# A change to a kernel

A Trainium2 kernel in Tile for eight cores. Each change is traced through the code before it is run; then its result is given, and at the end why.

## The inputs

From the reference program:

~~~python
kernel_name = 'mk_adaln_d1_jaxref_r4_faec64'
~~~

The reference program's inputs, by name, type and shape, before any split over the cores:

~~~text
L0_attn_x: bfloat16 [4, 1024, 1024]
L0_attn_wq_w: bfloat16 [1024, 1024]
L0_attn_wq_b: bfloat16 [1024]
L0_attn_wk_w: bfloat16 [1024, 256]
L0_attn_wk_b: bfloat16 [256]
L0_attn_wv_w: bfloat16 [1024, 256]
L0_attn_wv_b: bfloat16 [256]
L0_attn_wo_w: bfloat16 [1024, 1024]
L0_attn_wo_b: bfloat16 [1024]
L0_ffn_router_w: bfloat16 [4, 1024]
L0_ffn_A: bfloat16 [4, 16, 1024]
L0_ffn_B: bfloat16 [4, 1024, 16]
L0_c: bfloat16 [4, 1024]
L0_wmod: bfloat16 [1024, 6144]
~~~

## The kernel

This version passes the check below. Lines that stand in the diff are not repeated here, as marked.

~~~python
import contextlib
import math
import numpy as np
import concourse.bass as bass
import concourse.tile as tile
from concourse import mybir
from concourse.libnrt import PhysicalAddress, get_dma_mask_from_physical, logical_to_physical_core_id
F32 = mybir.dt.float32
F16 = mybir.dt.float16
BF16 = mybir.dt.bfloat16
ALU = mybir.AluOpType
AF = mybir.ActivationFunctionType
AX = mybir.AxisListType
PSUM = bass.MemoryType.PSUM
EXP_SHIFT = -72.0
CHUNKS = [(0, 256), (256, 128), (384, 128)]
ENGINES_SAME, ENGINES_CROSS = 16, 8
SYNC_DEP = mybir.DependencyInfo(mybir.DependencyClass.Sync, mybir.DependencyReason.DATA)
def input_shard_spec():
    return {"L0_attn_x": (("core_a", "core_b"), "hbm", None)}
def _peer(arm, rank):
    phys = logical_to_physical_core_id(arm.logical - arm.logical % 8 + rank, arm.node_id_4)
    me = int(arm) % 128
    pa = PhysicalAddress.from_phys(phys, node_id=arm.node_id_4)
    mask = get_dma_mask_from_physical(me, phys)
# ... lines 26 to 51 stand in the diff
    wq, wk, wv, wo = (ins["L0_attn_w%s_w" % k] for k in "qkvo")
    bq, bk, bv, bo = (ins["L0_attn_w%s_b" % k] for k in "qkvo")
    router, A, B = ins["L0_ffn_router_w"], ins["L0_ffn_A"], ins["L0_ffn_B"]
    out = outs[0][:, :, :].rearrange("b s d -> (b s) d")
    groups = [list(range(8))]
    pool_only = [mybir.EngineType.Pool]
    in_order = {mybir.EngineType.PE, mybir.EngineType.Activation, mybir.EngineType.DVE}
    pid = nc.partition_id()
    batch = pid // 2
    def after(inst, *earlier):
        for e in earlier:
            tc.add_manual_dep(inst.ins, e.ins.name, SYNC_DEP, reason="keeps the DMA queues free for the exchange")
    with (
        tc.sbuf_pool(name="cst", bufs=1) as cst,
        tc.sbuf_pool(name="wrk", bufs=2) as wrk,
        tc.sbuf_pool(name="ppool", bufs=10) as ppool,
        tc.tile_pool(name="psS", bufs=3, space=PSUM) as psS,
        tc.tile_pool(name="psO", bufs=1, space=PSUM) as psO,
        tc.tile_pool(name="psM", bufs=1, space=PSUM) as psM,
        tc.tile_pool(name="dram", bufs=1, space=bass.MemoryType.DRAM) as dram,
        contextlib.ExitStack() as stack,
    ):
        nc.scalar.preload_act_table_set("natural_log_exp_and_others")
        csb = cst.tile([32, 128], BF16, name="csb")
        nc.sync.dma_start(csb[:], cin[:, :].rearrange("b (c p) -> (b c) p", p=128))
        ident_d = nc.inline_tensor(np.eye(128, dtype=np.float32))
        identf = cst.tile([128, 128], F32, name="identf")
        nc.scalar.dma_start(identf[:], ident_d[:])
        xs = cst.tile([128, 4, 1024], BF16, name="xs")
        xrows = x[0].rearrange("(t p) d -> p t d", p=128)
        wmA = cst.tile([128, 8, 256], BF16, name="wmA")
        wmB = cst.tile([128, 8, 512], BF16, name="wmB")
        wmv = wmod[:, :].rearrange("(c p) n -> p c n", p=128)
        for t in range(2):
            nc.sync.dma_start(xs[:, t], xrows[:, t])
        nc.sync.dma_start(wmA[:], wmv[:, :, bass.ds(pid * 256, 256)])
        for t in range(2, 4):
            nc.sync.dma_start(xs[:, t], xrows[:, t])
        wks = cst.tile([128, 8, 256], BF16, name="wks")
# ... lines 91 to 109 stand in the diff
        V = [[cst.tile([128, 4, 4, 33], F16, name="V%d%d" % (k, i)) for i in range(2)] for k in range(2)]
        land = dram.tile([3, 8, 128, 1024], BF16, name="land")
        last = cst.tile([128, 2, 8, 512], BF16, name="last")
        cc = stack.enter_context(tc.collective(
            replica_groups=groups, sems=11,
# ... lines 115 to 131 stand in the diff
            mps = psM.tile([128, nb, 4], F32, tag="m", name="mps")
            for c in range(8):
                for j in range(nb):
                    nc.tensor.matmul(
# ... lines 136 to 219 stand in the diff
                for c in range(8):
                    nc.tensor.matmul(
# ... lines 222 to 242 stand in the diff
            wov = wo[:, :].rearrange("(cc j f d) n -> j d cc f n", cc=2, j=4, f=4)
            for j in range(4):
                for i in range(2):
                    after(nc.sync.dma_start(wos[32 * j : 32 * j + 32, 4 * i : 4 * i + 4], wov[j, :, i]), evacs["v1"])
            after(nc.sync.dma_start(arows[0:64, :], A[:, :, :].rearrange("e r d -> (e r) d")), evacs["v1"])
# ... lines 248 to 256 stand in the diff
        ARM = cst.tile([128, 8, 68], F16, name="ARM")
        abias = cst.tile([128, 68], F32, name="abias")
        bg = cst.tile([128, 8, 64], F16, name="bg")
        BG = cst.tile([64, 1024], F16, name="BG")
        gah = cst.tile([128, 8], F16, name="gah")
# ... lines 262 to 271 stand in the diff
                nc.vector.tensor_scalar_add(sgn[:], sgn[:], -1.0)
                nc.vector.tensor_mul(g_, g_, sgn[:])
# ... lines 274 to 291 stand in the diff
                for k in range(4):
                    c = hf * 4 + k
                    nc.tensor.transpose(ps[:, k], arows[:, c * 128 : (c + 1) * 128], identb[0:68, 0:68])
                nc.vector.tensor_copy(ART[:, hf * 4 : hf * 4 + 4], ps[:])
# ... lines 296 to 400 stand in the diff
                cols = slice(nh * 512, (nh + 1) * 512)
# ... lines 402 to 443 stand in the diff
            top = wrk.tile([128, 8], F32, name="top", tag="top")
# ... lines 445 to 452 stand in the diff
                gt[:].rearrange("p e o -> p (e o)"), ml[:, 64:68], top[:, 1:2], ex[:], ALU.is_ge, ALU.mult, accum_out=gs[:]
            )
            nc.vector.reciprocal(gs[:], gs[:])
            mg = wrk.tile([128, 4, 16], F16, name="mg", tag="mg")
# ... lines 457 to 468 stand in the diff
                nc.tensor.matmul(ps[:], mgT[:], BG[:, cols], start=True, stop=True)
# ... lines 470 to 476 stand in the diff
        def send(t, nh):
            cols = slice(0, 1024) if nh is None else slice(nh * 512, (nh + 1) * 512)
            sem = s_y[t + (nh or 0)]
            whole = land[t] if nh is None else last[:, nh]
            for arm in tc.SwitchCoreId(pool_only):
                rank = arm.logical % 8
                if rank == 0:
                    cc.wait_inc(sem, 3 * ENGINES_SAME + 4 * ENGINES_CROSS, acquire=[whole])
                else:
                    to, n = _peer(arm, 0)
                    assert n == (ENGINES_SAME if rank < 4 else ENGINES_CROSS)
                    dst = land[t, rank] if nh is None else last[:, nh, rank]
                    cc.remote_dma(dst, ysb[:, t, cols], remote_sem=sem, **to)
            with tc.If(pid == 0):
                nc.sync.dma_start(ov[t, :, 0, cols], ysb[:, t, cols])
                if nh is None:
                    nc.sync.dma_start(ov[t, :, 1:8], land[t, 1:8].rearrange("r p d -> p r d"))
                else:
                    nc.sync.dma_start(ov[t, :, 1:4, cols], last[:, nh, 1:4])
# ... lines 496 to 516 stand in the diff
~~~

## The check

Each version is built for the chip and then run in the instruction-level simulator with its race detector on. The run must end, and the outputs must be finite and agree with the reference within bounds. A version can fail by a data race, a semaphore race, a deadlock, NaN or inf, wrong values, a read of memory that it has not written, or a refusal by the build. The simulator fills memory that was never written with NaN and refuses most reads of bytes that still belong to an earlier tile. Tile gives a tile its slot at its first write; tiles of one tag take their slots in the order in which the code first writes them, while other ready work may be reordered; a deadlock over slots is found when the kernel is built. The race detector takes semaphore waits and drains, with what follows from them, as order. Queue order serves between TensorE's matmuls and transposes, except in the row-tile case below; on another engine it does not order a compute instruction's write after an earlier compute instruction's read, whatever the distance. It also counts as data races, when nothing orders them, two engines on one PSUM bank and 32-partition quadrant, reads included; two matmuls from different row tiles of one tiling mode into one bank and quadrant; and two Pool instructions in which different Q7 cores both read or both write the same 16 partitions, the cores being counted from each operand's start partition. A wait on an engine's compute instruction covers its earlier compute instructions. Most reads of SBUF or PSUM bytes last written under another tensor's name are refused, padding included.

## Change 1, to the kernel above

~~~diff
--- before.py
+++ after.py
@@ -26,26 +26,48 @@
     return {"pid": pa.pnc, "routing_id": pa.rid, "dma_engine_mask": mask}, bin(mask).count("1")
 class Jobs:
     def __init__(self):
-        self.queue, self.credit = [], 0.0
-    def add(self, name, gen):
-        self.queue.append((name, gen))
-    def step(self):
-        name, gen = self.queue[0]
+        self.queue, self.now, self.credit = [], 0, 0.0
+    def add(self, name, gen, behind=None):
+        self.queue.append([name, gen, 0, behind])
+    def ready(self, job):
+        return job[2] <= self.now and not any(j[0] == job[3] for j in self.queue)
+    def advance(self, job):
         try:
-            return next(gen)
+            size, wait, held = next(job[1])
         except StopIteration:
-            self.queue.pop(0)
-            return 0.0
+            self.queue.remove(job)
+            return 0.0, False
+        job[2] = self.now + wait
+        if held:
+            self.queue.remove(job)
+            self.queue.insert(0, job)
+            job[2] = self.now
+        self.held = held
+        return size, held
+    held = False
     def spend(self, credit):
-        self.credit = min(self.credit + credit, 2 * credit)
-        while self.queue and self.credit > 0:
-            self.credit -= self.step()
+        self.now += 1
+        self.credit = min(self.credit, 0.0) + credit
+        while self.credit > 0:
+            job = next((j for j in self.queue if self.ready(j)), None)
+            if job is None:
+                return
+            was_held = self.held
+            size, held = self.advance(job)
+            self.credit -= size
+            if was_held and not held:
+                self.credit = min(self.credit, 0.0)
     def finish(self, name):
-        while any(n == name for n, _ in self.queue):
-            self.step()
+        while any(j[0] == name for j in self.queue):
+            job = self.queue[0] if self.held else next(j for j in self.queue if j[0] == name)
+            self.advance(job)
     def drain(self):
         while self.queue:
-            self.step()
+            self.now += 1
+            for job in list(self.queue):
+                if job in self.queue and self.ready(job):
+                    while self.advance(job)[1]:
+                        pass
 def kernel(tc, ins, outs):
     nc = tc.nc
     x, wmod, cin = ins["L0_attn_x"], ins["L0_wmod"], ins["L0_c"]
@@ -91,19 +113,13 @@
         nc.sync.dma_start(wks[:], wk[:, :].rearrange("(c p) n -> p c n", p=128))
         brow = cst.tile([10, 128], BF16, name="brow")
         for i in range(2):
-            nc.scalar.dma_start(
+            nc.gpsimd.dma_start(
                 brow[4 * i : 4 * i + 4, :].rearrange("g (j d) -> g j d", j=4),
                 bq[512 * i : 512 * i + 512].rearrange("(j f d) -> f j d", j=4, f=4),
             )
-        nc.scalar.dma_start(brow[8:10, :], bk[:].rearrange("(g p) -> g p", p=128))
+        nc.gpsimd.dma_start(brow[8:10, :], bk[:].rearrange("(g p) -> g p", p=128))
         bvb = cst.tile([128, 256], BF16, name="bvb")
-        nc.scalar.dma_start(bvb[:], bv[:].unsqueeze(0).to_broadcast([128, 256]))
-        ident = cst.tile([128, 128], F16, name="ident")
-        nc.vector.tensor_copy(ident[:], identf[:])
-        identb = cst.tile([128, 128], BF16, name="identb")
-        nc.vector.tensor_copy(identb[:], identf[:])
-        epsv = cst.tile([128, 1], F32, name="epsv")
-        nc.vector.memset(epsv[:], 1e-5)
+        nc.gpsimd.dma_start(bvb[:], bv[:].unsqueeze(0).to_broadcast([128, 256]))
         mallA = cst.tile([128, 8, 8], F32, name="mallA")
         mallB = cst.tile([128, 8, 16], F32, name="mallB")
         KT = [cst.tile([128, 2, 512], F16, name="KT%d" % k) for k in range(2)]
@@ -115,17 +131,23 @@
             shared_outs=[mallA[:], mallB[:], KT[1][:], V[1][0][:], V[1][1][:], land[:], last[:]],
         ))
         s_mod, s_k, s_v, s_y = cc.sems[0:2], cc.sems[2:4], cc.sems[4:6], cc.sems[6:11]
+        stack.enter_context(tc.manual_schedule(engines=in_order))
+        epsv = cst.tile([128, 1], F32, name="epsv")
+        nc.vector.memset(epsv[:], 1e-5)
         sil = cst.tile([32, 128], F32, name="sil")
         nc.vector.tensor_scalar(sil[:], csb[:], -80.0, -1.0, ALU.max, ALU.mult)
         nc.scalar.activation(sil[:], sil[:], AF.Exp)
-        nc.vector.tensor_scalar_add(sil[:], sil[:], 1.0)
-        nc.vector.reciprocal(sil[:], sil[:])
+        nc.scalar.activation(sil[:], sil[:], AF.Ln, bias=1.0)
+        nc.scalar.activation(sil[:], sil[:], AF.Exp, scale=-1.0)
+        ident = cst.tile([128, 128], F16, name="ident")
+        nc.vector.tensor_copy(ident[:], identf[:])
+        identb = cst.tile([128, 128], BF16, name="identb")
+        nc.vector.tensor_copy(identb[:], identf[:])
         silh = cst.tile([32, 128], F16, name="silh")
         nc.vector.tensor_mul(silh[:], sil[:], csb[:])
         tp = psM.tile([128, 32], F16, tag="m", name="tp")
         nc.tensor.transpose(tp[:], silh[:], ident[0:32, 0:32])
         silT = cst.tile([128, 4, 8], F16, name="silT")
-        nc.vector.tensor_copy(silT[:].rearrange("p b c -> p (b c)"), tp[:])
         modA = cst.tile([128, 16], F32, name="modA")
         modB = cst.tile([128, 32], F32, name="modB")
         def modulation(wm, nb, mall, sem, mod):
@@ -136,84 +158,118 @@
                         mps[:, j, :], wm[:, c, j * 128 : (j + 1) * 128], silT[:, :, c],
                         start=(c == 0 and j == 0), stop=(c == 7 and j == nb - 1),
                     )
+            yield
             mloc = cst.tile([128, nb * 4], F32, name="mloc%d" % nb)
-            copy = nc.vector.tensor_copy(mloc[:], mps[:].rearrange("p j b -> p (j b)"))
+            evacs["mod%d" % nb] = nc.vector.tensor_copy(mloc[:], mps[:].rearrange("p j b -> p (j b)"))
             inc = cc.remote_dma_broadcast_einops(mall[:], mloc[:], remote_sem=sem, repeat="R p f -> S p R f")
             cc.wait_inc(sem, inc, acquire=[mall[:]])
-            return copy
-        def pick_batch(mall, mod):
+            yield
             nc.vector.tensor_copy(
                 mod[:], mall[:].rearrange("p r (j b) -> p (r j) b", b=4)[:, :, bass.ds(batch, 1)].rearrange("p n b -> p (n b)")
             )
-        gate1 = modulation(wmA, 2, mallA, s_mod[0], modA)
-        pick_batch(mallA, modA)
+            yield
+        evacs = {}
         sa, ca = modA[:, 0:8], modA[:, 8:16]
         ga, sb, cb, gb = (modB[:, 8 * v : 8 * v + 8] for v in range(4))
-        nc.vector.tensor_scalar_add(ca, ca, 1.0)
-        wqs = cst.tile([128, 8, 1024], BF16, name="wqs")
-        wqv = wq[:, :].rearrange("(c p) n -> p c n", p=128)
-        wvs = cst.tile([128, 8, 256], BF16, name="wvs")
-        after(nc.sync.dma_start(wqs[:, :, 0:512], wqv[:, :, 0:512]), gate1)
-        after(nc.sync.dma_start(wvs[:], wv[:, :].rearrange("(c p) n -> p c n", p=128)), gate1)
-        def layernorm(src, dst):
-            st = wrk.tile([128, 2, 6], F32, name="st", tag="st")
-            nc.vector.bn_stats(st[:, 0], src[:, 0:512])
-            nc.vector.bn_stats(st[:, 1], src[:, 512:1024])
-            mv = wrk.tile([128, 2], F32, name="mv", tag="mv")
-            nc.vector.bn_aggr(mv[:], st[:].rearrange("p a b -> p (a b)"))
-            lnv = wrk.tile([128, 1], F32, name="lnv", tag="lnv")
-            nc.scalar.activation(lnv[:], mv[:, 1:2], AF.Ln, bias=epsv[:])
-            rstd = wrk.tile([128, 1], F32, name="rstd", tag="rstd")
-            nc.scalar.activation(rstd[:], lnv[:], AF.Exp, scale=-0.5)
-            nc.vector.tensor_scalar(dst, src, mv[:, 0:1], rstd[:], ALU.subtract, ALU.mult)
+        first_mod = modulation(wmA, 2, mallA, s_mod[0], modA)
         hT = cst.tile([128, 8, 512], F16, name="hT")
         xh = cst.tile([128, 4, 1024], F16, name="xh", tag="xh_osb")
         tps = [psS.tile([128, 4, 512], F16, tag="s", name="tps%d" % k) for k in range(2)]
         warm = psO.tile([128, 512], F32, tag="o", name="warm")
-        for t in range(4):
-            layernorm(xs[:, t], xh[:, t])
-            for k in range(5):
+        stats = [cst.tile([128, 12], F32, name="st%d" % t) for t in range(4)]
+        mvs = [cst.tile([128, 4], F32, name="mv%d" % t) for t in range(4)]
+        def ln_stats(t):
+            nc.vector.bn_stats(stats[t][:, 0:6], xs[:, t, 0:512])
+            nc.vector.bn_stats(stats[t][:, 6:12], xs[:, t, 512:1024])
+            nc.vector.bn_aggr(mvs[t][:, 0:2], stats[t][:])
+            nc.scalar.activation(mvs[t][:, 2:3], mvs[t][:, 1:2], AF.Ln, bias=epsv[:])
+            nc.scalar.activation(mvs[t][:, 2:3], mvs[t][:, 2:3], AF.Exp, scale=-0.5)
+        def ln_apply(t, on_act):
+            mean, rstd, nmr = mvs[t][:, 0:1], mvs[t][:, 2:3], mvs[t][:, 3:4]
+            if on_act:
+                nc.vector.scalar_tensor_tensor(nmr, mean, -1.0, rstd, ALU.mult, ALU.mult)
+                nc.scalar.activation(xh[:, t], xs[:, t], AF.Identity, bias=nmr, scale=rstd)
+            else:
+                nc.vector.tensor_scalar(xh[:, t], xs[:, t], mean, rstd, ALU.subtract, ALU.mult)
+        def turn(t):
+            for c in range(8):
+                nc.tensor.transpose(tps[c // 4][:, c % 4, t * 128 : (t + 1) * 128], xh[:, t, c * 128 : (c + 1) * 128], ident[:])
+        def warm_up(t, n):
+            for k in range(n):
                 nc.tensor.matmul(warm[:], identb[:], xs[:, t, 0:512], start=True, stop=True)
-            for c in range(8):
-                nc.tensor.transpose(tps[c // 4][:, c % 4, t * 128 : (t + 1) * 128], xh[:, t, c * 128 : (c + 1) * 128], ident[:])
+        bps = psM.tile([128, 10], BF16, tag="m", name="bps")
+        bcol = cst.tile([128, 10], F32, name="bcol")
+        ln_stats(0)
+        nc.vector.tensor_copy(silT[:].rearrange("p b c -> p (b c)"), tp[:])
+        warm_up(0, 5)
+        ln_stats(1)
+        ln_apply(0, True)
+        turn(0)
+        next(first_mod)
+        ln_apply(1, True)
+        ln_stats(2)
+        next(first_mod)
+        turn(1)
+        ln_stats(3)
+        ln_apply(2, True)
+        warm_up(1, 2)
+        nc.tensor.transpose(bps[:], brow[:], identb[0:10, 0:10])
+        nc.vector.tensor_copy(bcol[:], bps[:])
+        ln_apply(3, False)
+        turn(2)
+        warm_up(2, 2)
+        turn(3)
+        next(first_mod)
+        nc.vector.tensor_scalar_add(ca, ca, 1.0)
         for c in range(8):
             src = tps[c // 4][:, c % 4]
-            if c % 2 == 0:
+            if c not in (1, 3, 6):
                 nc.vector.tensor_scalar(hT[:, c], src, ca[:, c : c + 1], sa[:, c : c + 1], ALU.mult, ALU.add)
             else:
                 nc.scalar.activation(hT[:, c], src, AF.Identity, bias=sa[:, c : c + 1], scale=ca[:, c : c + 1])
-        bps = psM.tile([128, 10], BF16, tag="m", name="bps")
-        nc.tensor.transpose(bps[:], brow[:], identb[0:10, 0:10])
-        bcol = cst.tile([128, 10], F32, name="bcol")
-        nc.vector.tensor_copy(bcol[:], bps[:])
+        wqs = cst.tile([128, 8, 1024], BF16, name="wqs")
+        wqv = wq[:, :].rearrange("(c p) n -> p c n", p=128)
+        wvs = cst.tile([128, 8, 256], BF16, name="wvs")
+        after(nc.sync.dma_start(wqs[:, :, 0:512], wqv[:, :, 0:512]), evacs["mod2"])
+        after(nc.sync.dma_start(wvs[:], wv[:, :].rearrange("(c p) n -> p c n", p=128)), evacs["mod2"])
         for i in range(2):
             nc.gpsimd.memset(V[0][i][:, :, :, 32:33], 1.0)
         QT = cst.tile([128, 8, 512], F16, name="QT")
         wqg = wqs[:].rearrange("p c (i j f d) -> p c i f j d", i=2, j=4, f=4)
         wqp = cst.tile([128, 8, 8, 128], BF16, name="wqp")
-        evacs = {}
         def send_pair(dst, src, sem):
             for arm in tc.SwitchCoreId(pool_only):
                 to, n = _peer(arm, (arm.logical % 8) ^ 1)
                 assert n == ENGINES_SAME
                 cc.remote_dma(dst, src, remote_sem=sem, **to)
             cc.wait_inc(sem, ENGINES_SAME, acquire=[dst])
+        def pieces(c):
+            return c in (2, 5)
         def k_proj(i, pool, tag):
             ps = pool.tile([128, 512], F32, tag=tag, name="kps")
             for c in range(8):
                 nc.tensor.matmul(ps[:], wks[:, c, i * 128 : (i + 1) * 128], hT[:, c], start=(c == 0), stop=(c == 7))
-                if c % 2:
-                    yield 2.0
-            evacs["k%d" % i] = nc.vector.tensor_scalar_add(KT[0][:, i], ps[:], bcol[:, 8 + i : 9 + i])
+                if pieces(c):
+                    yield 3.0, 0, True
+            for h in range(2):
+                evacs["k%d" % i] = nc.vector.tensor_scalar_add(
+                    KT[0][:, i, 256 * h : 256 * h + 256], ps[:, 256 * h : 256 * h + 256], bcol[:, 8 + i : 9 + i]
+                )
             send_pair(KT[1][:, i], KT[0][:, i], s_k[i])
+            yield 2.0, 0, False
+        def q_order(g):
+            nc.vector.tensor_copy(wqp[:, g].rearrange("p c (j d) -> p c j d", d=32), wqg[:, :, g // 4, g % 4])
         def q_proj(g, pool, tag):
-            nc.vector.tensor_copy(wqp[:, g].rearrange("p c (j d) -> p c j d", d=32), wqg[:, :, g // 4, g % 4])
+            if g:
+                q_order(g)
             ps = pool.tile([128, 512], F32, tag=tag, name="qps")
             for c in range(8):
                 nc.tensor.matmul(ps[:], wqp[:, g, c], hT[:, c], start=(c == 0), stop=(c == 7))
-                if c % 2:
-                    yield 2.0
-            nc.vector.tensor_scalar_add(QT[:, g], ps[:], bcol[:, g : g + 1])
+                if pieces(c):
+                    yield 3.0, 0, True
+            for h in range(2):
+                nc.vector.tensor_scalar_add(QT[:, g, 256 * h : 256 * h + 256], ps[:, 256 * h : 256 * h + 256], bcol[:, g : g + 1])
+            yield 2.0, 0, False
         def v_proj(i, pool, tag):
             ps = pool.tile([128, 4, 4, 32], F32, tag=tag, name="vps")
             for t in range(4):
@@ -222,21 +278,26 @@
                         ps[:, t].rearrange("p j d -> p (j d)"), hT[:, c, t * 128 : (t + 1) * 128], wvs[:, c, i * 128 : (i + 1) * 128],
                         start=(c == 0), stop=(c == 7),
                     )
-                yield 2.0
+                if t < 3:
+                    yield 2.0, 0, True
             evacs["v%d" % i] = nc.vector.tensor_add(
                 V[0][i][:, :, :, 0:32], ps[:],
                 bvb[:, i * 128 : (i + 1) * 128].rearrange("p (j d) -> p j d", d=32).unsqueeze(1).to_broadcast([128, 4, 4, 32]),
             )
             send_pair(V[1][i][:], V[0][i][:], s_v[i])
-        for gen in (k_proj(0, psS, "s"), q_proj(0, psM, "m"), v_proj(0, psS, "s")):
+            yield 2.0, 0, False
+        q_order(0)
+        for gen in (k_proj(0, psS, "s"), q_proj(0, psM, "m")):
             for _ in gen:
                 pass
-        after(nc.sync.dma_start(wqs[:, :, 512:1024], wqv[:, :, 512:1024]), evacs["v0"])
-        after(nc.sync.dma_start(wmB[:], wmv[:, :, bass.ds(2048 + pid * 512, 512)]), evacs["v0"])
         wos = cst.tile([128, 8, 1024], BF16, name="wos")
         arows = cst.tile([68, 1024], BF16, name="arows")
         bsb = cst.tile([128, 8, 4, 16], BF16, name="bsb")
         bob = cst.tile([128, 1024], BF16, name="bob")
+        def middle_loads():
+            after(nc.sync.dma_start(wqs[:, :, 512:1024], wqv[:, :, 512:1024]), evacs["v0"])
+            after(nc.sync.dma_start(wmB[:], wmv[:, :, bass.ds(2048 + pid * 512, 512)]), evacs["v0"])
+            yield 0.0, 0, False
         def late_loads():
             first = nc.sync.dma_start(bob[:], bo[:].unsqueeze(0).to_broadcast([128, 1024]))
             after(first, evacs["v1"])
@@ -248,9 +309,9 @@
             after(nc.sync.dma_start(arows[64:68, :], router[:, :]), evacs["v1"])
             for e in range(4):
                 after(nc.sync.dma_start(bsb[:, :, e], B[e].rearrange("(c p) r -> p c r", p=128)), evacs["v1"])
-            yield 0.0
+            yield 0.0, 0, False
         wog = wos[:].bitcast(F16)
-        gabc = cst.tile([128, 1024], F32, name="gabc")
+        gabc = cst.tile([128, 1024], F16, name="gabc")
         gw = cst.tile([128, 1024], F32, name="gw")
         xb3 = cst.tile([128, 1024], F32, name="xb3")
         ART = cst.tile([128, 8, 68], F16, name="ART")
@@ -262,10 +323,11 @@
         sbh = cst.tile([128, 8], F16, name="sbh")
         sgn = cst.tile([128, 8], F32, name="sgn")
         def second_modulation():
-            modulation(wmB, 4, mallB, s_mod[1], modB)
-            yield 1.0
-        def gates():
-            pick_batch(mallB, modB)
+            mod = modulation(wmB, 4, mallB, s_mod[1], modB)
+            next(mod)
+            next(mod)
+            yield 2.0, 4, False
+            next(mod)
             nc.vector.tensor_scalar_add(cb, cb, 1.0)
             for g_ in (ga, gb):
                 nc.vector.tensor_scalar(sgn[:], g_, 0.0, 2.0, ALU.is_ge, ALU.mult)
@@ -274,18 +336,20 @@
                 nc.vector.scalar_tensor_tensor(g_, g_, 0.25, sgn[:], ALU.max, ALU.mult)
             nc.vector.tensor_copy(gah[:], ga)
             nc.vector.tensor_copy(sbh[:], sb)
-            yield 1.0
+            yield 1.0, 1, False
+        def gates():
             for hf in range(2):
                 ps = psM.tile([128, 512], F32, tag="m", name="gps")
                 for k in range(4):
                     c = hf * 4 + k
                     nc.tensor.matmul(ps[:, k * 128 : (k + 1) * 128], gah[:, c : c + 1].to_broadcast([128, 128]), ident[:], start=True, stop=True)
                 nc.vector.tensor_copy(gabc[:, hf * 512 : (hf + 1) * 512], ps[:])
-                yield 1.0
-            for c in range(8):
-                nc.gpsimd.tensor_mul(wog[:, c], wos[:, c], gabc[:])
+                yield 1.0, 1, False
             nc.gpsimd.tensor_mul(gw[:], bob[:], gabc[:])
             nc.gpsimd.tensor_add(xb3[:], xs[:, 3], gw[:])
+            for c in range(8):
+                nc.vector.tensor_mul(wog[:, c], wos[:, c], gabc[:])
+                yield 0.5, 1, False
         def ffn_weights():
             for hf in range(2):
                 ps = psM.tile([128, 4, 68], BF16, tag="m", name="aps")
@@ -296,105 +360,84 @@
                 for k in range(4):
                     c = hf * 4 + k
                     nc.vector.tensor_scalar_mul(ARM[:, c], ART[:, c], cb[:, c : c + 1])
-                yield 1.0
+                yield 1.0, 1, False
             ps = psM.tile([128, 68], F32, tag="m", name="abps")
             for c in range(8):
                 nc.tensor.matmul(ps[:], sbh[:, c : c + 1].to_broadcast([128, 128]), ART[:, c], start=(c == 0), stop=(c == 7))
             nc.vector.tensor_copy(abias[:], ps[:])
-            yield 1.0
+            yield 1.0, 1, False
             for c in range(8):
                 nc.vector.tensor_scalar(bg[:, c], bsb[:, c].rearrange("p e r -> p (e r)"), gb[:, c : c + 1], 4.0, ALU.mult, ALU.mult)
-            yield 1.0
+            yield 1.0, 1, False
             ps = psM.tile([64, 8, 128], F16, tag="m", name="bgps")
             for c in range(8):
                 nc.tensor.transpose(ps[:, c], bg[:, c], ident[:])
             nc.vector.tensor_copy(BG[:], ps[:].rearrange("p c q -> p (c q)"))
-            yield 2.0
+            yield 2.0, 1, False
         scale = 1.0 / math.sqrt(32.0)
         osb = cst.tile([128, 4, 1024], F16, name="osb", tag="xh_osb")
-        def attention(q0, nq, jobs, credit, own_first):
+        ptiles, otile = {}, {}
+        def scores(ch, g, kg):
+            q0, nq = CHUNKS[ch]
+            kpu = 512 // nq
+            sp = [psS.tile([128, 2, kpu, nq], F32, tag="s", name="sp%d" % hp) for hp in range(2)]
+            for kk in range(kpu):
+                for j in range(4):
+                    kt = kg * kpu + kk
+                    nc.tensor.matmul(
+                        sp[j // 2][:, j % 2, kk, :],
+                        KT[kt // 4][32 * j : 32 * j + 32, g // 4, kt % 4 * 128 : (kt % 4 + 1) * 128],
+                        QT[32 * j : 32 * j + 32, g, q0 : q0 + nq],
+                        start=True, stop=True,
+                    )
+            for hp in range(2):
+                pt = ppool.tile([128, 2, kpu, nq], BF16, tag="p", name="pt")
+                nc.scalar.activation(pt[:], sp[hp][:], AF.Exp, bias=EXP_SHIFT, scale=scale)
+                ptiles[ch, g, kg, hp] = pt
+        def pv(ch, g, kg):
+            q0, nq = CHUNKS[ch]
             nqt, kpu = nq // 128, 512 // nq
-            per_g = 8 // kpu
-            pairs = [(g, kg) for g in range(8) for kg in range(per_g)]
-            score_order = list(pairs)
-            if own_first:
-                h = per_g // 2
-                own = [(g, kg) for g in range(2) for kg in range(h)]
-                peer = [(g, kg) for g in range(2) for kg in range(h, per_g)]
-                score_order = own + peer + pairs[2 * per_g :]
-            pv_order = list(pairs)
-            ptiles, otile, done = {}, {}, set()
-            def scores(pr, hp):
-                g, kg = pr
-                sp = psS.tile([128, 2, kpu, nq], F32, tag="s", name="sp")
+            last_kg = 8 // kpu - 1
+            if kg == 0:
+                otile[0] = psO.tile([128, nqt, 4, 33], F32, tag="o", name="ot")
+            ot = otile[0]
+            for hp in range(2):
+                pt = ptiles.pop((ch, g, kg, hp))
                 for kk in range(kpu):
+                    kt = kg * kpu + kk
                     for j2 in range(2):
                         j = hp * 2 + j2
-                        kt = kg * kpu + kk
-                        nc.tensor.matmul(
-                            sp[:, j2, kk, :],
-                            KT[kt // 4][32 * j : 32 * j + 32, g // 4, kt % 4 * 128 : (kt % 4 + 1) * 128],
-                            QT[32 * j : 32 * j + 32, g, q0 : q0 + nq],
-                            start=True, stop=True,
-                        )
-                pt = ppool.tile([128, 2, kpu, nq], BF16, tag="p", name="pt")
-                nc.scalar.activation(pt[:], sp[:], AF.Exp, bias=EXP_SHIFT, scale=scale)
-                ptiles[pr, hp] = pt
-            def pv(pr):
-                g, kg = pr
-                if kg == 0:
-                    otile[g] = psO.tile([128, nqt, 4, 33], F32, tag="o", name="ot")
-                ot = otile[g]
-                for hp in range(2):
-                    pt = ptiles.pop((pr, hp))
-                    for kk in range(kpu):
-                        kt = kg * kpu + kk
-                        for j2 in range(2):
-                            j = hp * 2 + j2
-                            for t in range(nqt):
-                                nc.tensor.matmul(
-                                    ot[:, t, j, :], pt[:, j2, kk, t * 128 : (t + 1) * 128], V[kt // 4][g // 4][:, kt % 4, j, :],
-                                    start=(kg == 0 and hp == 0 and kk == 0 and j2 == 0 and t == 0),
-                                    stop=(kg == per_g - 1 and hp == 1 and kk == kpu - 1 and j2 == 1 and t == nqt - 1),
-                                )
-                if kg == per_g - 1:
-                    rl = wrk.tile([128, nqt, 4, 1], F32, name="rl", tag="rl")
-                    nc.vector.reciprocal(rl[:], ot[:, :, :, 32:33])
-                    t0 = q0 // 128
-                    nc.vector.tensor_mul(
-                        osb[:, t0 : t0 + nqt, g * 128 : (g + 1) * 128].rearrange("p t (j d) -> p t j d", d=32),
-                        ot[:, :, :, 0:32], rl[:].to_broadcast([128, nqt, 4, 32]),
-                    )
-            for pr in score_order:
-                jobs.finish("q%d" % pr[0])
-                if pr[0] >= 4:
-                    jobs.finish("v1")
-                scores(pr, 0)
-                scores(pr, 1)
-                jobs.spend(credit)
-                for _ in range(2):
-                    if pv_order and pv_order[0] in done:
-                        pv(pv_order.pop(0))
-                done.add(pr)
-            while pv_order:
-                pv(pv_order.pop(0))
+                        for t in range(nqt):
+                            nc.tensor.matmul(
+                                ot[:, t, j, :], pt[:, j2, kk, t * 128 : (t + 1) * 128], V[kt // 4][g // 4][:, kt % 4, j, :],
+                                start=(kg == 0 and hp == 0 and kk == 0 and j2 == 0 and t == 0),
+                                stop=(kg == last_kg and hp == 1 and kk == kpu - 1 and j2 == 1 and t == nqt - 1),
+                            )
+            if kg == last_kg:
+                rl = wrk.tile([128, nqt, 4, 1], F32, name="rl", tag="rl")
+                nc.vector.reciprocal(rl[:], ot[:, :, :, 32:33])
+                t0 = q0 // 128
+                nc.vector.tensor_mul(
+                    osb[:, t0 : t0 + nqt, g * 128 : (g + 1) * 128].rearrange("p t (j d) -> p t j d", d=32),
+                    ot[:, :, :, 0:32], rl[:].to_broadcast([128, nqt, 4, 32]),
+                )
+                if g == 7:
+                    for t in range(t0, t0 + nqt):
+                        jobs.add("tail%d" % t, tail(t), "tail%d" % (t - 2))
         ysb = cst.tile([128, 4, 1024], BF16, name="ysb")
         def tail(t):
             final = t == 3
             pool, tag = (psS, "s") if final else (psM, "m")
             ps = pool.tile([128, 8, 128], F16, tag=tag, name="otp")
             oT = wrk.tile([128, 8, 128], F16, name="oT", tag="oT")
-            for hf in range(2):
-                for c in range(4 * hf, 4 * hf + 4):
-                    nc.tensor.transpose(ps[:, c], osb[:, t, c * 128 : (c + 1) * 128], ident[:])
-                if not final:
-                    yield 1.0
-                if final and hf == 0:
-                    nc.scalar.copy(oT[:, 0:4], ps[:, 0:4])
-                elif final:
-                    nc.vector.tensor_copy(oT[:, 4:8], ps[:, 4:8])
-            if not final:
+            for c in range(8):
+                nc.tensor.transpose(ps[:, c], osb[:, t, c * 128 : (c + 1) * 128], ident[:])
+            if final:
+                nc.scalar.copy(oT[:, 0:4], ps[:, 0:4])
+                nc.vector.tensor_copy(oT[:, 4:8], ps[:, 4:8])
+            else:
                 nc.vector.tensor_copy(oT[:], ps[:])
+            yield 2.0, 1, False
             x1 = wrk.tile([128, 1024], F32, name="x1", tag="x1")
             st = wrk.tile([128, 2, 6], F32, name="st2", tag="st2")
             for nh in range(2):
@@ -402,42 +445,43 @@
                 ps = pool.tile([128, 512], F32, tag=tag, name="wops")
                 for c in range(8):
                     nc.tensor.matmul(ps[:], oT[:, c], wog[:, c, cols], start=(c == 0), stop=(c == 7))
-                    if c % 2:
-                        yield 2.0
+                    if pieces(c):
+                        yield 3.0, 0, True
                 if final:
                     nc.vector.tensor_add(x1[:, cols], ps[:], xb3[:, cols])
+                    nc.vector.bn_stats(st[:, nh], x1[:, cols])
                 else:
                     nc.vector.tensor_add(x1[:, cols], ps[:], gw[:, cols])
                     nc.gpsimd.tensor_add(x1[:, cols], x1[:, cols], xs[:, t, cols])
-                nc.vector.bn_stats(st[:, nh], x1[:, cols])
+                yield 2.0, 1 + 2 * nh, False
+            if not final:
+                for nh in range(2):
+                    nc.vector.bn_stats(st[:, nh], x1[:, nh * 512 : (nh + 1) * 512])
             mv = wrk.tile([128, 2], F32, name="mv2", tag="mv2")
             nc.vector.bn_aggr(mv[:], st[:].rearrange("p a b -> p (a b)"))
-            lnv = wrk.tile([128, 1], F32, name="lnv2", tag="lnv2")
-            nc.scalar.activation(lnv[:], mv[:, 1:2], AF.Ln, bias=epsv[:])
+            yield 0.0, 1, False
             rstd = wrk.tile([128, 1], F32, name="rstd2", tag="rstd2")
-            nc.scalar.activation(rstd[:], lnv[:], AF.Exp, scale=-0.5)
+            nc.scalar.activation(rstd[:], mv[:, 1:2], AF.Ln, bias=epsv[:])
+            nc.scalar.activation(rstd[:], rstd[:], AF.Exp, scale=-0.5)
+            yield 0.0, 1, False
             xh2 = wrk.tile([128, 1024], F16, name="xh2", tag="xh2")
             for nh in range(2):
                 cols = slice(nh * 512, (nh + 1) * 512)
                 nc.vector.tensor_scalar(xh2[:, cols], x1[:, cols], mv[:, 0:1], rstd[:], ALU.subtract, ALU.mult)
-            yield 1.0
+            yield 0.0, 1, False
             ps = pool.tile([128, 8, 128], F16, tag=tag, name="htp")
             hT2 = wrk.tile([128, 8, 128], F16, name="hT2", tag="hT2")
-            for hf in range(2):
-                for c in range(4 * hf, 4 * hf + 4):
-                    nc.tensor.transpose(ps[:, c], xh2[:, c * 128 : (c + 1) * 128], ident[:])
-                if not final:
-                    yield 1.0
-                if final and hf == 0:
-                    nc.scalar.copy(hT2[:, 0:4], ps[:, 0:4])
-                elif final:
-                    nc.vector.tensor_copy(hT2[:, 4:8], ps[:, 4:8])
-            if not final:
+            for c in range(8):
+                nc.tensor.transpose(ps[:, c], xh2[:, c * 128 : (c + 1) * 128], ident[:])
+            if final:
+                nc.scalar.copy(hT2[:, 0:4], ps[:, 0:4])
+                nc.vector.tensor_copy(hT2[:, 4:8], ps[:, 4:8])
+            else:
                 nc.vector.tensor_copy(hT2[:], ps[:])
+            yield 2.0, 1, False
             ps = pool.tile([128, 68], F32, tag=tag, name="mips")
             for c in range(8):
                 nc.tensor.matmul(ps[:], hT2[:, c], ARM[:, c], start=(c == 0), stop=(c == 7))
-            yield 1.0
             ml = wrk.tile([128, 72], F32, name="ml", tag="ml")
             nc.vector.memset(ml[:, 68:72], -3.0e38)
             nc.vector.tensor_add(ml[:, 0:68], ps[:], abias[:])
@@ -445,8 +489,10 @@
             nc.vector.max(top[:], ml[:, 64:72])
             nm = wrk.tile([128, 1], F32, name="nm", tag="nm")
             nc.vector.tensor_scalar_mul(nm[:], top[:, 0:1], -1.0)
+            yield 2.0, 1, False
             ex = wrk.tile([128, 4], F32, name="ex", tag="ex")
             nc.scalar.activation(ex[:], ml[:, 64:68], AF.Exp, bias=nm[:])
+            yield 0.0, 1, False
             gt = wrk.tile([128, 4, 1], F32, name="gt", tag="gt")
             gs = wrk.tile([128, 1], F32, name="gs", tag="gs")
             nc.vector.scalar_tensor_tensor(
@@ -457,12 +503,12 @@
             nc.vector.scalar_tensor_tensor(
                 mg[:], ml[:, 0:64].rearrange("p (e r) -> p e r", r=16), gs[:], gt[:].to_broadcast([128, 4, 16]), ALU.mult, ALU.mult
             )
-            yield 1.0
+            yield 0.0, 1, False
             ps = pool.tile([64, 128], F16, tag=tag, name="mgps")
             nc.tensor.transpose(ps[:], mg[:].rearrange("p e r -> p (e r)"), ident[:])
             mgT = wrk.tile([64, 128], F16, name="mgT", tag="mgT")
             nc.vector.tensor_copy(mgT[:], ps[:])
-            yield 1.0
+            yield 1.0, 1, False
             for nh in range(2):
                 cols = slice(nh * 512, (nh + 1) * 512)
                 ps = pool.tile([128, 512], F32, tag=tag, name="dps")
@@ -470,7 +516,7 @@
                 nc.vector.tensor_add(ysb[:, t, cols], ps[:], x1[:, cols])
                 if final:
                     send(t, nh)
-                yield 1.0
+                yield 1.0, 1, False
             if not final:
                 send(t, None)
         ov = out.rearrange("(r t p) d -> t p r d", t=4, p=128)
@@ -496,21 +542,41 @@
                     nc.scalar.dma_start(ov[t, :, 4:8, cols], last[:, nh, 4:8])
         jobs = Jobs()
         jobs.add("q1", q_proj(1, psM, "m"))
-        jobs.add("q2", q_proj(2, psM, "m"))
+        jobs.add("v0", v_proj(0, psM, "m"))
+        jobs.add("middle", middle_loads())
+        for g in (2, 3):
+            jobs.add("q%d" % g, q_proj(g, psM, "m"))
         jobs.add("k1", k_proj(1, psM, "m"))
         jobs.add("v1", v_proj(1, psM, "m"))
         jobs.add("late", late_loads())
-        jobs.add("q3", q_proj(3, psM, "m"))
         jobs.add("q4", q_proj(4, psM, "m"))
         jobs.add("mod", second_modulation())
-        jobs.add("q5", q_proj(5, psM, "m"))
-        jobs.add("q6", q_proj(6, psM, "m"))
+        for g in (5, 6, 7):
+            jobs.add("q%d" % g, q_proj(g, psM, "m"))
         jobs.add("gates", gates())
-        jobs.add("q7", q_proj(7, psM, "m"))
         jobs.add("ffn", ffn_weights())
-        with tc.manual_schedule(engines=in_order):
-            for q0, nq in CHUNKS:
-                attention(q0, nq, jobs, 2.5, q0 == 0)
-                for t in range(q0 // 128, (q0 + nq) // 128):
-                    jobs.add("tail%d" % t, tail(t))
-            jobs.drain()
+        steps = []
+        for ch, (q0, nq) in enumerate(CHUNKS):
+            steps += [(ch, g, kg) for g in range(8) for kg in range(8 * nq // 512)]
+        half = 4 * CHUNKS[0][1] // 512
+        own = [(0, g, kg) for g in range(2) for kg in range(half)]
+        peer = [(0, g, kg) for g in range(2) for kg in range(half, 2 * half)]
+        order = own + peer + steps[4 * half :]
+        credits = {1: 0.0, 2: 8.0, 3: 4.0, 4: 4.0}
+        done = set()
+        for n, step in enumerate(order):
+            if step[0] == 0:
+                jobs.finish("q%d" % step[1])
+                if step[1] >= 4:
+                    jobs.finish("v1")
+            scores(*step)
+            jobs.spend(credits.get(n + 1, 3.0 if n < 28 else 2.5))
+            if n >= 3:
+                jobs.finish("v0")
+                for _ in range(2):
+                    if steps and steps[0] in done:
+                        pv(*steps.pop(0))
+            done.add(step)
+        while steps:
+            pv(*steps.pop(0))
+        jobs.drain()
~~~

### Trace

1. Hunks, in order.
- `Jobs`: `now`, per-job wait, `behind`, `held`.
- Loads of `brow` and `bvb` move to `nc.gpsimd`; `ident`, `identb`, `epsv` move down.
- `manual_schedule` is entered through `stack`, right after the collective. The sigmoid becomes Exp, Ln, Exp on ScalarE; the `silT` copy moves later.
- `modulation` becomes a generator. LayerNorm is split into `ln_stats`, `ln_apply`, `turn`, with new tiles `stats`, `mvs`. The `hT` engine split changes.
- Projections yield (size, wait, held), and K and Q evacuate in halves. V0 becomes a psM job; `middle_loads` is a job.
- `gabc` is F16; the `wog` products move from Pool to DVE.
- `scores` interleaves two `sp` tiles; `pv` adds tails; `tail` has new yields. The driver loop is new.

2. psM (one slot, tag "m") in the prologue. PE, ACT and DVE now run in program order, so a tile whose release stands after the next tile's first write could deadlock. The order is: `tp` written; `silT` copy after `ln_stats(0)`; `mps` at the first `next(first_mod)`; `mloc` copy at the second; then `bps` and its copy to `bcol`; then qps of `q_proj(0)`. Each release stands before the next first write. psS: `tps0`, `tps1` and `kps` fill three slots, and the first `sp` tiles follow the `hT` reads. Closed by `evacs["mod%d" % nb] = nc.vector.tensor_copy(mloc[:]...` standing before `nc.tensor.transpose(bps[:]...`.

3. Prologue values. `sil` = -max(c,-80); Exp, then Ln with bias 1, then Exp with scale -1 gives 1/(1+exp(-c)). `nmr` = -mean*rstd, so ACT Identity gives (x-mean)*rstd. Columns 0:2, 2:3 and 3:4 of `mvs[t]` are written by bn_aggr, ACT and DVE before they are read. `silT` is written before the `mps` matmuls. Immediate biases already occur as `bias=EXP_SHIFT`. The operands are legal.

4. `hT` reads: tps is F16 and c takes 1 KiB, so banks hold c pairs (0,1), (2,3), (4,5), (6,7). DVE and ACT share three of them. Is that a collision? The Trainium skill's PSUM page makes two readers on one bank and quadrant an error, but both reads belong to one Tile tensor, and Tile serializes same-bank accesses of two engines within a tensor. Closed.

5. `scores`: the row tile is j, from partition 32*j. `sp` is [128,2,kpu,nq] F32 with kpu*nq=512, so each j%2 is one 2 KiB bank. j=0 and j=1 have two banks of sp[0]; j=2 and j=3 have two of sp[1]. No bank takes two row tiles at once, and slot reuse waits for the exp that read the slot. With three slots, sp[1] of step n+1 waits for the hp=0 exp of step n, which is earlier in ACT order. No race and no cycle.

6. Held logic. Could another job take psM while a projection is mid-accumulation? A held job goes to index 0 with `job[2] = self.now`; `spend` takes the first ready job, `finish` uses `self.queue[0] if self.held`, and `drain` meets index 0 first. Every generator's last yield is held=False, and each such yield stands after the evacuation of its ps. `second_modulation` yields only after its second `next(mod)`, past the mloc copy. Closed.

7. Driver by hand. n=0 credit 0. n=1 credit 8: q1 spends 3+3+2. n=2: `finish("q1")`, then two V0 pieces. n=3: the other two, with `evacs["v0"]`; `finish("v0")` precedes the first pv. n=4: `middle`, then q2 begins. q2 takes n=4-6, q3 7-9, k1 10-12, v1 13-15. All of these have wait 0, so `middle` and `late` cannot run before v0 and v1, and their evacs keys exist. g=4 starts at n=16: k1 is done, q4 is finished by force, and v1 is complete.

8. Waits reorder jobs: can `gates` run before `gah` is written? At n=16 (now=17) `late` runs, then mod issues and sleeps until 21; 1 credit starts q5 (to -2). q5 ends at n=18; q6 spans n=19-21. n=22 (now=23): mod's second part writes `gah`, `sbh`, `cb`, `gb`; q7 starts. q7 ends at n=24. n=25 (now=26): `gates` hf=0 and `ffn` hf=0. So `gah` is written three steps earlier. Closed.

9. Is `wog` fully scaled before a tail reads it? A held tail at index 0 could starve `gates`, and unscaled bf16 bits would then be read as F16. `gates`: hf=1 at n=26, c=0 at n=27, one c per step, c=5 at n=32, c=6 at n=33, c=7 at n=34. `ffn`: abps 27, bg 28, BG 29. pv lags scores by one step, so (0,7,3) runs at n=32 and adds tail0 and tail1 after that spend. n=33: c=6 (credit 2.0), then tail0's transposes (0). n=34 (now=35): `gates` stands first and emits c=7; tail0, ready at 35, then emits wops c=0..2. The last product precedes the first read by one job in the same spend. Tight, but closed. `ARM`, `abias`, `BG`, `gw`, `xb3` are all written earlier.

10. ppool, 10 slots. Live after scores: 8 at n=3, back to 4 after two pv; 6 at n=4, 8 at n=5, 8 at n=6, 6 at n=7. Never above 10. Each g's kg runs 0..3 in pv order, so each `otile[0]` group stays whole. psO has one slot; the `warm` writes precede all `ot` writes.

11. wrk, two slots per tag. tail2 is behind tail0 and tail3 behind tail1, so at most two tails are alive, even if a held tail1 moves ahead. A tail leaves the queue only after its last tile use. In drain, tail3 uses psS after all scores. No slot cycle.

12. Pool and other cores. Every core queues the mod sends, then k0, v0, k1, v1, mod, with each wait after its own send, so no ring of waits forms. Rank 0's wait in `send` delays only its own later Pool adds; the other ranks do not depend on them. The `s_y` counts are unchanged and each wait has its own semaphore.

13. `wog` in place: same positions, element by element, and `wog` is a bitcast of `wos`, so the name is kept. `gabc` in F16 copies an identity product of the F16 `gah`, hence exact. The gpsimd loads neither cast nor transpose. `gabc` shrinks by 2 KiB, against a few hundred bytes of new statistics tiles, so space does not tighten.

14. Weighing: no fault is certain and none was followed to a failure. The riskiest new access is tail0's read of `wog` beside the waiting `gates` job; it is closed by `nc.vector.tensor_mul(wog[:, c], wos[:, c], gabc[:])` for c=7 coming first in the spend of n=34. Remaining doubt lies with builder behaviour over the wider manual schedule. The forecast is a pass.

Verdict before the run: it passes the check (chance of passing: 80 in 100).

### Result

The version passed the check.

## Why change 1 passed

A near version deadlocked:

~~~text
concourse.bass_interp.DeadlockException: Deadlock detected!
Tile x1_4506 (needed by I-4597, InstTensorTensor from kernel.py::452) is waiting for a slot of tag 'x1' (without tag= or offset=, a tile's tag is its name) of pool 'wrk' (bufs=2); all of that tag's slots are held by x1_3782, x1_4098.
Tile wops_4640 (needed by I-4641, InstMatmult from kernel.py::445) is waiting for a slot of tag 'm' of pool 'psM' (bufs=1); all of that tag's slots are held by wops_4508.
If the tiles on a line above must be live at the same time, raise bufs= for their tag or give some of them another tag.
[cut]
~~~

From that version to this one:

~~~diff
--- before.py
+++ after.py
@@ -28,6 +28,8 @@
     def __init__(self):
         self.queue, self.now, self.credit = [], 0, 0.0
-    def add(self, name, gen):
-        self.queue.append([name, gen, 0])
+    def add(self, name, gen, behind=None):
+        self.queue.append([name, gen, 0, behind])
+    def ready(self, job):
+        return job[2] <= self.now and not any(j[0] == job[3] for j in self.queue)
     def advance(self, job):
         try:
@@ -48,5 +50,5 @@
         self.credit = min(self.credit, 0.0) + credit
         while self.credit > 0:
-            job = next((j for j in self.queue if j[2] <= self.now), None)
+            job = next((j for j in self.queue if self.ready(j)), None)
             if job is None:
                 return
@@ -64,5 +66,5 @@
             self.now += 1
             for job in list(self.queue):
-                if job in self.queue and job[2] <= self.now:
+                if job in self.queue and self.ready(job):
                     while self.advance(job)[1]:
                         pass
@@ -422,5 +424,5 @@
                 if g == 7:
                     for t in range(t0, t0 + nqt):
-                        jobs.add("tail%d" % t, tail(t))
+                        jobs.add("tail%d" % t, tail(t), "tail%d" % (t - 2))
         ysb = cst.tile([128, 4, 1024], BF16, name="ysb")
         def tail(t):
~~~

It holds because at most two tails are alive at once. The `wrk` tags such as `x1` have `bufs=2`, and PE, ACT and DVE run in the order traced, so a third tail's first write of `x1` must not be traced before an earlier tail's last use of its slot.

Tail2 and tail3 are added after the last pv of their chunks, while earlier tails may still be waiting on their own yields. The line that holds them back is `return job[2] <= self.now and not any(j[0] == job[3] for j in self.queue)`, with `jobs.add("tail%d" % t, tail(t), "tail%d" % (t - 2))`. Tail2 starts only when tail0 has left the queue, tail3 only when tail1 has. A tail leaves at StopIteration, after its last use of `x1`.

The near version lacks exactly this. Its message shows a third `x1` waiting while `x1_3782` and `x1_4098` hold both slots, and a later `wops_4640` waiting for the one psM slot held by `wops_4508`. Likely the add into the third `x1` had to evacuate `wops_4508`, while the older tail that had to free an `x1` stood behind `wops_4640` in the traced order. That is a cycle found at build time; no program existed.

On a chip. No chip run of this version is shown, and a pass in the simulator leaves that open.

The trace in hindsight. The forecast was right. Step 11 decided it: "tail2 is behind tail0 and tail3 behind tail1, so at most two tails are alive" is the real protection, and the near run shows the deadlock without it. Step 14 nevertheless named the `wog` read as the riskiest place; the near run points to the slots of `x1` and psM.

Two statements are false; neither changes the forecast. Step 12 says "Rank 0's wait in `send` delays only its own later Pool adds". `cc.wait_inc(sem, 3 * ENGINES_SAME + 4 * ENGINES_CROSS, acquire=[whole])` itself runs nothing on Pool and holds no engine; rank 0's later accesses to `whole`, here the output DMAs that read `land` or `last`, wait for the count. Step 10 says "Each g's kg runs 0..3"; that holds for the first chunk only, since with nq=128 kg runs 0..1, and each group still stays whole.

To carry over. When a change lets several generator jobs interleave under a manual schedule, count how many can hold each tag's slots at once against `bufs`, and find the line that stops one more from starting.
